# A change to a kernel

A Trainium2 kernel in raw Bass. Each change is traced through the code before it is run; then its result is given, and at the end why.

## The inputs

From the reference program:

~~~python
kernel_name = 'mk_gnn_resnorm_d2_gnn_r8_0cd9f9'
~~~

The reference program's inputs, by name, type and shape:

~~~text
x: float32 [12500, 128]
src: int32 [400000]
dst: int32 [400000]
edge_attr_64: float32 [400000, 64]
edge_weight: float32 [400000]
node_vec: float32 [12500]
L0_gnn_time_w: float32 [32]
L0_gnn_time_b: float32 [32]
L0_gnn_Wq: float32 [128, 128]
L0_gnn_bq: float32 [128]
L0_gnn_Wk: float32 [128, 128]
L0_gnn_bk: float32 [128]
L0_gnn_Wv: float32 [128, 128]
L0_gnn_bv: float32 [128]
L0_gnn_We: float32 [96, 128]
L0_gnn_Wskip: float32 [128, 128]
L0_gnn_bskip: float32 [128]
L1_gnn_W: float32 [128, 128]
L1_gnn_b: float32 [128]
~~~

## The kernel

This version passes the check below. Parts that the changes do not touch are left out, as marked.

~~~python
from contextlib import ExitStack
import numpy as np
import concourse.bass as bass
from concourse import mybir
F32 = mybir.dt.float32
I32 = mybir.dt.int32
BF16 = mybir.dt.bfloat16
ALU = mybir.AluOpType
ACT = mybir.ActivationFunctionType
AX = mybir.AxisListType
P = 128
G = 4
UNROLL0, UNROLL1 = 16, 8
ROUND = 8
BATCH = 2
# ... lines 16 to 31 left out
def build(nc, x, src, dst, attr, weight, node_vec, time_w, time_b, Wq, bq, Wk, bk, Wv, bv, We, Wskip, bskip, W1, b1, out):
    N, C = x.shape
    E, MSG = attr.shape
    TD = time_w.shape[0]
    HEADS, CH = 2, C // 2
    KV = 2 * C + 1
# ... lines 38 to 42 left out
    STEPS = -(-(ST + NB - 1) // UNROLL0) * UNROLL0
# ... lines 44 to 53 left out
    CHUNK = G * UNROLL1
# ... lines 55 to 64 left out
    assert UNROLL0 == 2 * ROUND and ROUND % BATCH == 0 and TILES == (ST - 1) * G + 1
    ctx = ExitStack()
    with ctx:
# ... lines 68 to 90 left out
        We1 = sb("We1", [TD + MSG, C])
        wrow = sb("wrow", [P, TD])
        brow = sb("brow", [P, TD])
# ... lines 94 to 104 left out
        VS = 2 * ROUND
# ... lines 106 to 113 left out
        vR = room(VS * G * HEADS * HB).rearrange("p (s g h c) -> p s g h c", s=VS, g=G, h=HEADS)
        base_of = room(STEPS)
        node_of = room(STEPS)
        turns = room(BATCH * G * TD).rearrange("p (b t) -> p b t", t=TD)
        wv = room(2 * G * HEADS * HB).rearrange("p (s g h c) -> p s g h c", s=2, g=G, h=HEADS)
        qb = room(QS * C).rearrange("p (s c) -> p s c", s=QS)
        took = room(VS * G * 4).rearrange("p (s g a) -> p s g a", s=VS, g=G)
# ... lines 121 to 126 left out
        before = sb("before", [P, 1])
# ... lines 128 to 131 left out
        KS = 8
        kv = sb("kv", [P, KS, G, KV])
        kv_flat = kv[:, :, :, :].rearrange("p s g c -> p (s g c)")
        idx = sb("idx", [P, KS, G], I32)
        feat = sb("feat", [P, KS, G, TD + MSG])
        feat_flat = feat[:, :, :, :].rearrange("p s g c -> p (s g c)")
# ... lines 138 to 144 left out
        featT = featT_all[0:TD + MSG, :, :]
        rel = sb("rel", [P, 2, BATCH * G])
        kve_all = sb("kve", [P, KS * G * C + 4])
# ... lines 148 to 172 left out
        RING_T = 8 * CHUNK
        ring_t = part(RING_T * 4).rearrange("p (t a) -> p t a", a=4)
        taken = part(KS * G * 4).rearrange("p (s g a) -> p s g a", s=KS, g=G)
        in_blk = part(G * P).bitcast(BF16).rearrange("p (k e) -> p k e", k=2)
        rel1 = part(KS * G // 2).bitcast(BF16).rearrange("p (s g) -> p s g", g=G)
        off1 = part(KS * G).rearrange("p (s g) -> p s g", g=G)
        seg_rel = part(2 * SEGMENT * 2).rearrange("p (h b a) -> p h b a", h=2, a=2)
        pick1 = part(2 * G).rearrange("p (s g) -> p s g", g=G)
        assert rest1[0] <= KS * G * KV
# ... lines 182 to 187 left out
        assert MT * 2 * (C + 1) <= KS * G * C + 4 and PER * (ENDS - BEGIN) <= KS * G * C + 4 and PER % MT == 0 and PER % RING1 == 0
        seg_oh = oh_all[:, RING1 * G * P:RING1 * G * P + SEG_OH * SEGMENT * 2 * P].rearrange("p (h b a n) -> p h b a n", h=SEG_OH, b=SEGMENT, a=2)
        assert MT == 4 * SEGMENT and UNROLL1 % (MT // SEGMENT) == 0
        blk_row = feat_flat[:, RING1 * 2 * P:RING1 * 2 * P + KS * G * P // 2].bitcast(BF16).rearrange("p (k e) -> p k e", k=KS)
# ... lines 192 to 246 left out
        featT_ps = banks[1][0:TD + MSG, :]
# ... lines 248 to 260 left out
        s_tdump, s_ndump, s_took, s_gather = sem("s_tdump"), sem("s_ndump"), sems("s_took", ROUND), sems("s_gather", KS)
        s_msg, s_q, s_bc, s_drow = sems("s_msg", KS), sems("s_q", QS), sems("s_bc", QS), sem("s_drow")
        s_oh, s_oht, s_rel0, s_pen, s_gap = sem("s_oh"), sem("s_oht"), sem("s_rel0"), sem("s_pen"), sem("s_gap")
        s_rel, s_arg, s_ang, s_enc, s_feat, s_featc = sem("s_rel"), sem("s_arg"), sem("s_ang"), sem("s_enc"), sem("s_feat"), sem("s_featc")
# ... lines 265 to 297 left out
        def wait(eng, s, value):
            if not isinstance(value, int) or value > 0:
                eng.wait_ge(s, value)
        class Step:
            def __init__(self, i, k, unroll=UNROLL0):
                self.i, self.k, self.unroll = i + k // unroll, k % unroll, unroll
                self.s = unroll * self.i + self.k
            def before(self, n):
                return self.s - n + 1
            def batch(self):
                return self.unroll // BATCH * self.i + self.k // BATCH
            def round(self):
                return self.unroll // ROUND * self.i + self.k // ROUND
            def use(self, slots):
                return self.unroll // slots * self.i + self.k // slots + 1
        LOOPS, LOOPS1 = STEPS // UNROLL0, STEPS1 // UNROLL1
        def Step1(i, k):
            return Step(i, k, UNROLL1)
        def exists(st, steps):
            return not isinstance(st.s, int) or 0 <= st.s < steps
        def encodings(st):
            k = st.k % KS
            return feat[:, k:k + BATCH, :, 0:TD].rearrange("p s g c -> p (s g) c")
        def at(i, k, *stages, steps=STEPS, unroll=UNROLL0):
            for stage_of, ahead in stages:
                if exists(Step(i, k + ahead, unroll), steps):
                    stage_of(Step(i, k + ahead, unroll))
        def first_of(k, ahead, n):
            return (k + ahead) % n == 0
        def near_loop(eng, lo, hi):
            return nc.Fori(lo, hi, engines=(eng.engine,), hint_back_edge=True, head_slot={eng.engine: 0})
        def pipeline(eng, body):
            body(-1)
            body(0)
            with near_loop(eng, 1, LOOPS - 2) as i:
                body(i)
            body(LOOPS - 2)
            body(LOOPS - 1)
        def rounds(eng, body, loops=LOOPS):
            body(0)
            with near_loop(eng, 1, loops - 1) as i:
                body(i)
            body(loops - 1)
        def second(eng, body):
            body(-2, True, False)
            body(-1, True, False)
            body(0, True, False)
            with near_loop(eng, 1, BEGIN - 1) as i:
                body(i, True, False)
            body(BEGIN - 1, True, True)
            body(BEGIN, True, True)
            with near_loop(eng, BEGIN + 1, LOOPS1 - 1) as i:
                body(i, True, True)
            body(LOOPS1 - 1, True, True)
            body(LOOPS1 - 1, False, True)
            with near_loop(eng, LOOPS1, ENDS - 1) as i:
                body(i, False, True)
            body(ENDS - 1, False, True)
        def at1(i, k, *stages):
            for stage_of, ahead in stages:
                st = Step1(i, k + ahead)
                if exists(st, STEPS1):
# ... lines 360 to 393 left out
        def node_rounds(eng, body):
            body(0)
            with eng.Fori(1, FG // 2 - 1) as i:
                body(i)
            body(FG // 2 - 1)
# ... lines 399 to 418 left out
        def _(sp):
# ... lines 420 to 428 left out
            for j, (w, b) in enumerate(((Wq, bq), (Wskip, bskip), (Wk, bk), (Wv, bv))):
                sp.dma_start(W[:, j * C:(j + 1) * C], w).then_inc(s_load, 16)
                sp.dma_start(bias[:, j * C:(j + 1) * C], b.rearrange("(a c) -> a c", a=1).to_broadcast([P, C])).then_inc(s_load, 16)
            sp.dma_start(We1[:, :], We).then_inc(s_load, 16)
            for row, v in ((wrow, time_w), (brow, time_b)):
                sp.dma_start(row[:, :], v.rearrange("(a d) -> a d", a=1).to_broadcast([P, TD])).then_inc(s_load, 16)
            sp.dma_start(W1n[:, :], W1).then_inc(s_load, 16)
            sp.dma_start(b1b[:, :], b1.rearrange("(a c) -> a c", a=1).to_broadcast([P, C])).then_inc(s_load, 16)
# ... lines 437 to 489 left out
            def SpStep(i, k):
                return Step(i, k, ROUND)
            def parity(i):
                return i & 1 if isinstance(i, int) else within(sp.compute_val(i & 1), 1)
            def took_load(st, grp, half, landed=0, formed=0):
                wait(sp, s_took[st.k], landed)
                if st.k == 0:
                    wait(sp, s_rel0, formed)
                slot = half * ROUND + st.k
                if not isinstance(half, int):
                    slot = within(slot, VS - 1)
                sp.dma_start(took[:, bass.ds(slot, 1), :, :].rearrange("p s g a -> p (s g) a"),
                             tables_d[:, bass.ds(grp * G, G), :]).then_inc(s_took[st.k], 16)
            def step_load(st, half, other, landed, formed, freed, rows, walked):
                k, r, n = st.k, st.k % QS, 2 * st.k
                follows = exists(SpStep(st.i + 1, 0), STEPS)
                later, row, rest, blk = several(mybir.EngineType.SP, walk_i[0:1, k, :], E)
                later, grp = within(later, GROUPS - 1), within(blk * -1 + st.s, GROUPS - 1)
                row, rest, blk = within(row, E - P), within(rest, E - G * P), within(blk, NB - 1)
                if k == ROUND - 1 and follows:
                    sp.dma_start(walk_i[:, :, :], walk_d[bass.ds(ROUND * (st.i + 1), ROUND), :].rearrange("(o s) a -> o s a", o=1)).then_inc(s_steps, 16)
                if follows:
                    took_load(SpStep(st.i + 1, k), later, other, landed, formed)
                from_prev = nodes_d[bass.ds(grp * G * P, G * P + 1)].rearrange("(a n) -> a n", a=1).to_broadcast([2, G * P + 1])
                wait(sp, s_feat, st.before(KS))
                sp.dma_start(feat[:, k, 0, TD:TD + MSG], attr[bass.ds(row, P), :]).then_inc(s_msg[k], 16)
                sp.dma_start(feat[:, k, 1:G, TD:TD + MSG],
                             attr[P:E, :][bass.ds(rest, (G - 1) * P), :].rearrange("(g p) c -> p g c", p=P)).then_inc(s_msg[k], 16)
                wait(sp, s_oht, st.before(QS))
                sp.dma_start(node_row_of[:, r, :], nodes_d[1:1 + GROUPS * G * P][bass.ds(grp * (G * P), G * P)].rearrange("(a n) -> a n", a=1)
                             .to_broadcast([P, G * P])).then_inc(s_bc[r], 16)
                wait(sp, s_qg, st.before(QS))
                sp.dma_start(qb[:, r, :], q_d[bass.ds(blk * P, P), :]).then_inc(s_q[r], 16)
                if k == 0:
                    wait(sp, s_pen, freed)
# ... lines 525 to 531 stand in the diff
            def step_loads(i):
                half, other = parity(i), parity(i + 1)
                landed, formed, freed, rows, walked = (v if isinstance(i, int) else sp.compute_val(v) for v in (16 * (i + 1), i, i - 1, 16 * ROUND * i, 16 * (i + 2)))
                for k in range(ROUND):
                    step_load(SpStep(i, k), half, other, landed, formed, freed, rows, walked)
            for k in range(ROUND):
                blk = several(mybir.EngineType.SP, blk_i[0:1, k:k + 1], NB - 1)[0]
                took_load(SpStep(0, k), within(blk * -1 + k, GROUPS - 1), 0)
            rounds(sp, step_loads, STEPS // ROUND)
            sp.wait_ge(s_wv, STEPS)
            sp.wait_ge(s_acc, STEPS)
            def close0_load(g, k):
                sp.dma_start(as_blocks(f_in[k]), rows_of(xs_d, g)).then_inc(s_fin[k], 16)
            close0_load(0, 0)
            close0_load(1, 1)
            with sp.Fori(0, FG // 2 - 1) as i:
                for k in range(2):
                    sp.wait_ge(s_f[k], F_PARTS * i + 4)
                    close0_load(2 * i + k + 2, k)
            def chunk_load(m):
                at = (m & 7) * CHUNK
                if not isinstance(m, int):
                    at = within(sp.compute_val(at), 7 * CHUNK)
                if not isinstance(m, int) or m > 1:
                    sp.wait_ge(s_posw, UNROLL1 * (m - 1) + 1)
                sp.dma_start(ring_t[:, bass.ds(at, CHUNK), :], tables_d[:, bass.ds(m * CHUNK, CHUNK), :]).then_inc(s_chunk, 16)
            def row_load(st):
                wait(sp, s_inblk, st.before(KS))
                sp.dma_start(blk_row[0:NB, st.k, :], blk_d[bass.ds(st.s * (G * P), G * P)].rearrange("(a n) -> a n", a=1)
                             .to_broadcast([NB, G * P])).then_inc(s_msg[st.k], 16)
# ... lines 562 to 569 left out
            def loads1(i, pairs, segs):
                if segs and pairs:
                    done = 16 * G * (UNROLL1 // RING1) * (i - 1)
                    freed = Step1(i, ROWS_AHEAD).before(KS)
# ... lines 574 to 589 left out
            for n in range(KS):
# ... lines 591 to 593 left out
            for n in range(KS, ROWS_AHEAD):
# ... lines 595 to 605 left out
            for n in range(STEPS1, STEPS1 + ROWS_AHEAD - UNROLL1):
                sp.wait_ge(s_msg[n % KS], LOADED + 16 * (n // KS + 1))
            with near_loop(sp, LOOPS1, ENDS) as i:
                loads1(i, False, True)
            def close1_store(g, k):
                sp.wait_ge(s_fdone, FG + g + 1)
                sp.dma_start(rows_of(out, g), as_blocks(f_out[k])).then_inc(s_gout[k], 16)
            with sp.Fori(0, FG // 2 - 1) as i:
                for k in range(2):
                    close1_store(2 * i + k, k)
            close1_store(FG - 2, 0)
            sp.wait_ge(s_fdone, 2 * FG)
            sp.dma_start(out[full:full + (FB - 1) * P, :].rearrange("(j p) c -> p j c", p=P),
                         as_blocks(f_out[1])[:, 0:FB - 1, :]).then_inc(s_gout[1], 16)
            sp.dma_start(out[N - TAIL:N, :], as_blocks(f_out[1])[0:TAIL, FB - 1, :]).then_inc(s_gout[1], 16)
            sp.wait_ge(s_gout[0], 16 * (FG // 2))
            sp.wait_ge(s_gout[1], 16 * (FG // 2) + 16)
        @block.gpsimd
        def _(pool):
            pool.iota(icol_i[:, :], pattern=[[0, 1]], base=0, channel_multiplier=1).then_inc(s_iota, 1)
            pool.iota(istep_i[:, :], pattern=[[1, STEPS]], base=0, channel_multiplier=0).then_inc(s_iota, 1)
            for k in range(2):
                pool.wait_ge(s_nout[k], 48 * (FG // 2))
            def gather_stage(st):
                k, j = st.k % KS, st.k
                pool.wait_ge(s_took[j % ROUND], 16 * st.use(ROUND))
                wait(pool, s_kve, st.before(KS))
                pool.nop(nofuse=True)
# ... lines 634 to 658 stand in the diff
            pool.tensor_copy(ipair, ipair_i).then_inc(s_pair, 1)
            pool.wait_ge(s_pair, 2)
            pool.memset(acc1[:, :], 0.0).then_inc(s_acc1, 1)
            pool.wait_ge(s_acc1, 1)
            pool.wait_ge(s_base1, 1)
            pool.tensor_scalar(place1_i, base1[64:65, :], HEADS * HB / P, None, ALU.mult).then_inc(s_pair, 1)
            pool.wait_ge(s_pair, 3)
            pool.wait_ge(s_left, 2)
            pool.tensor_tensor(ipair[0:1, :], ipair[0:1, :], base1[0:1, :], ALU.subtract).then_inc(s_pair, 1)
            pool.wait_ge(s_pair, 4)
            pool.tensor_scalar(col1_i, ipair[0:1, :], 1.0 / P, None, ALU.mult).then_inc(s_tab1, 1)
            def scatters(i):
                for k in range(UNROLL1):
                    st = Step1(i, k)
                    pool.wait_ge(s_rows, st.s + 1)
                    pool.wait_ge(s_idx1, st.s + 1)
                    pool.nop(nofuse=True)
                    for g in range(G):
                        pool.indirect_dma_start(msg_d, bass.IndirectOffsetOnAxis(ap=idx[:, k, g:g + 1], axis=0),
                                                sum_ring[:, k % RING1, g, :], None).then_inc(s_scat[k % RING1], 16)
            rounds(pool, scatters, LOOPS1)
        @block.tensor
        def _(pe):
            pe.wait_ge(s_ident, 1)
            def table_round(j, k, n):
                pe.wait_ge(s_tc, j + 1)
                wait(pe, s_tw, j - 1)
# ... lines 686 to 692 left out
            for bank, (lo, hi) in zip(WALK_BANKS, chunks(TILES - 1)):
                pe.matmul(bank[:, 0:hi - lo], ident[:, P - 1:P].to_broadcast([P, P]), dst_t[:, lo:hi], start=True, stop=True).then_inc(s_last, 1)
# ... lines 695 to 736 left out
            def feat_stage(st):
                k = st.k % KS
                pe.wait_ge(s_msg[k], 32 * st.use(KS))
                pe.wait_ge(s_enc, st.batch() + 1)
                wait(pe, s_featc, st.s)
                for g in range(G):
                    op = pe.transpose(featT_ps[:, g * P:(g + 1) * P], feat[:, k, g, :], ident[:, :])
                op.then_inc(s_feat, 1)
# ... lines 745 to 773 left out
            def small_stage(st):
# ... lines 775 to 780 left out
                for a, terms in enumerate((((pm[:, end:end + 1], plus),), ((pen[:, 0:1], plus), (ms[:, 0:1], minus)), ((gap[:, end:end + 1], plus),),
                                           ((drow[:, st.k // ROUND, 1:2], plus),))):
                    for j, (col, by) in enumerate(terms):
                        op = pe.matmul(small_ps[:, a * ROWS:(a + 1) * ROWS], col.to_broadcast([ROWS, P]), by, start=(j == 0), stop=(j == len(terms) - 1))
# ... lines 785 to 792 left out
            def body(i):
                for k in range(UNROLL0):
                    if first_of(k, 5, ROUND):
                        at(i, k, (alphaT_stage, 5))
                    at(i, k, (feat_stage, 15), (sum_stage, 1), (q_stage, 14), (e_stage, 15))
                    if first_of(k, 5, ROUND):
                        at(i, k, (small_stage, 5))
                    if first_of(k, 4, ROUND):
                        at(i, k, (newT_stage, 4))
            pipeline(pe, body)
# ... lines 803 to 815 left out
            def row1_stage(st):
                pe.wait_ge(s_rel1, st.s + 1)
                wait(pe, s_woh, st.before(2))
                for g in range(G):
                    op = pe.matmul(banks[(1, 6)[st.k % 2]][:, g * P:(g + 1) * P], rel1[:, st.k, g:g + 1].to_broadcast([P, P]), ident_b[:, :],
# ... lines 821 to 860 left out
        def _(act):
            act.wait_ge(s_const, 2)
            def table_round(j, k, n):
# ... lines 864 to 866 left out
                act.activation(here[:, :, 0].bitcast(I32), found[:, :, 0], ACT.Copy)
                act.activation(here[:, :, 3], found[:, :, 0], ACT.Copy)
                op = act.activation(here[:, :, 1:3], found[:, :, 1:3], ACT.Copy)
                op.then_inc(s_tw, 1)
            table_rounds(act, table_round)
            act.wait_ge(s_lut, 1)
            act.activation(lu_t, banks[2][:, 0:NB], ACT.Copy).then_inc(s_luc, 1)
            act.wait_ge(s_w1t, 1)
            act.activation(W1T[:, :], banks[5][:, 0:C], ACT.Copy).then_inc(s_w1c, 1)
            def turned(i):
                for n in range(2 * FB):
                    b = 2 * FB * i + n
                    act.wait_ge(s_xt, b + 1)
                    wait(act, s_proj, b - 1)
                    act.activation(xT[:, n % 2, :], banks[n % 2][:, 0:P], ACT.Copy).then_inc(s_xtc, 1)
            node_rounds(act, turned)
            def weigh_stage(st):
                n = st.round()
                act.wait_ge(s_ex, n + 1)
                act.wait_ge(s_kve, st.s + 1)
                wait(act, s_agg, st.before(2))
                for g in range(G):
                    for h in range(HEADS):
                        op = act.activation(wv[:, st.k % 2, g, h, :], vR[:, st.k, g, h, :], ACT.Copy,
                                            scale=weights[:, st.k // ROUND, g, st.k % ROUND, h:h + 1])
                op.then_inc(s_wv, 1)
            def featc_stage(st):
                act.wait_ge(s_feat, st.s + 1)
                wait(act, s_e, st.before(2))
                act.activation(featT[:, st.k % 2, :], featT_ps, ACT.Copy).then_inc(s_featc, 1)
            def sine_stage(st):
# ... lines 898 to 903 stand in the diff
                wait(act, s_new, n)
                wait(act, s_small, n)
                act.activation(gap, drow[:, par, 1:G * P + 1], ACT.Identity, scale=-1.0, bias=drow[:, par, 0:1]).then_inc(s_gap, 1)
            def smallc_stage(st):
                n = st.round()
                act.wait_ge(s_small, n + 1)
                wait(act, s_first, n)
                act.activation(small[:, :, :].rearrange("p a r -> p (a r)"), small_ps, ACT.Copy).then_inc(s_smallc, 1)
            def exp_stage(st):
                n = st.round()
                act.wait_ge(s_shift, n + 1)
                wait(act, s_wv, ROUND * (n - 1))
                act.activation(weights[:, st.k // ROUND, :, :, :].rearrange("p g s h -> p (g s h)"), shifted[:, :], ACT.Exp, bias=zero[:, :]).then_inc(s_ex, 1)
            def dropx_stage(st):
                n = st.round()
                act.wait_ge(s_drop, n + 1)
                wait(act, s_keep, 3 * n)
# ... lines 921 to 927 stand in the diff
                    at(i, k, (featc_stage, 15), (weigh_stage, 2), *sines, *gaps, *exps, *smalls)
            act.wait_ge(s_const2, 1)
            act.wait_ge(s_load, 16 * N_LOADS)
            pipeline(act, body)
            def root0(i, k):
                act.wait_ge(s_f[k], F_PARTS * (i + 1) - 1)
                act.activation(std[:, k, :], mv[:, k, :, 1], ACT.Sqrt, bias=eps[:, :]).then_inc(s_fsq, 1)
            def close0(i):
                for k in range(2):
                    root0(i, k)
            close0(0)
            act.wait_ge(s_pblk, len(chunks(PAIRS)))
            for bank, (lo, hi) in zip(WALK_BANKS, chunks(PAIRS)):
                op = act.activation(base1[:, lo:hi], bank[:, 0:hi - lo], ACT.Copy, scale=float(P))
            op.then_inc(s_base1, 1)
            with act.Fori(1, FG // 2) as i:
                close0(i)
            act.wait_ge(s_pblk, len(chunks(PAIRS)) + len(chunks(SEGS)))
            for bank, (lo, hi) in zip(WALK_BANKS, chunks(SEGS)):
                op = act.activation(seg_base[:, lo:hi], bank[:, 0:hi - lo], ACT.Copy, scale=float(-P))
            op.then_inc(s_base1, 1)
            def posw_stage(st):
                act.wait_ge(s_rank, st.s + 1)
                if st.k == 0:
                    act.wait_ge(s_chunk, 16 * (st.i + 1))
                act.activation(ring_t[:, bass.ds(ring_of(st), G), 0], banks[(0, 7)[st.k % 2]][:, 0:G], ACT.Copy).then_inc(s_posw, 1)
            def take1(st):
                cols = values(mybir.EngineType.Activation, col1_i, st, COLS - 1)
                act.wait_ge(s_posw, st.s + 1)
                wait(act, s_idx1, st.before(KS))
                for g in range(G):
                    at = within(cols[g] & (RING_T - 1), RING_T - 1)
                    op = act.activation(taken[:, st.k, g, :], ring_t[:, bass.ds(at, 1), :].rearrange("p t a -> p (t a)"), ACT.Copy)
                op.then_inc(s_take1, 1)
            def rows_out(st):
                act.wait_ge(s_sum, st.s + 1)
                wait(act, s_scat[st.k % RING1], 16 * G * (st.use(RING1) - 1))
                for g in range(G):
                    act.activation(sum_ring[:, st.k % RING1, g, 0:C], banks[2 + st.k % 2][:, g * P:(g + 1) * P], ACT.Copy, scale=taken[:, st.k, g, 2:3])
                act.activation(sum_ring[:, st.k % RING1, :, C], taken[:, st.k, :, 3], ACT.Copy).then_inc(s_rows, 1)
            def off_stage(st):
                act.wait_ge(s_rel1, st.s + 1)
                wait(act, s_pick, st.before(KS))
# ... lines 971 to 990 left out
        def _(dve):
# ... lines 992 to 1011 left out
            dve.tensor_scalar(trash[:, :], irow[:, 0:RING1 * G], float(P), icol[:, 0:1], ALU.mult, ALU.add)
# ... lines 1013 to 1015 left out
            dve.tensor_scalar(minus_id[:, :], ident[0:ROWS, 0:ROWS], -1.0, None, ALU.mult)
# ... lines 1017 to 1025 left out
            dve.tensor_scalar(raw[:, 1, 0:NT * P], raw_i[:, 1, 0:NT * P], FAR, None, ALU.mult)
            dve.tensor_scalar(raw[0:TREST, 1, NT * P:RAW], raw_i[0:TREST, 1, NT * P:RAW], FAR, None, ALU.mult).then_inc(s_far, 1)
            whole, last = (slice(0, P), slice(0, NT * P)), (slice(0, TREST), slice(NT * P, RAW))
            for ps, es in (whole, last):
                op = dve.tensor_scalar(raw[ps, 0, es], raw_i[ps, 0, es], 1.0 / P, -(P - 1) / (2.0 * P), ALU.mult, ALU.add)
# ... lines 1031 to 1036 left out
            for ps, es in (whole, last):
                op = dve.tensor_scalar(row_blk[ps, es], raw[ps, 0, es], MAGIC, None, ALU.subtract)
            op.then_inc(s_hist, 1)
            dve.wait_ge(s_tw, NT + 1)
            dve.tensor_scalar(thr[:, :], icol[:, :], float(P), float(P), ALU.mult, ALU.add).then_inc(s_cmp, 1)
# ... lines 1042 to 1060 left out
            dve.tensor_tensor(istep[:, :], istep[:, :], base_was[:, :], ALU.subtract).then_inc(s_cmp, 1)
# ... lines 1062 to 1064 left out
            dve.tensor_scalar(walk_all[:, :, 1], istep[0:1, :], float(G * P), float(E - P), ALU.mult, ALU.min)
            dve.tensor_scalar(walk_all[:, :, 2], istep[0:1, :], float(G * P), float(E - G * P), ALU.mult, ALU.min)
            dve.tensor_scalar(base_was[:, :], base_was[:, :], float(P), None, ALU.mult).then_inc(s_tab, 1)
            dve.wait_ge(s_load, 16 * N_LOADS)
            dve.tensor_scalar(W[:, 0:C], W[:, 0:C], CH ** -0.5, None, ALU.mult)
            dve.tensor_scalar(bias[:, 0:C], bias[:, 0:C], CH ** -0.5, None, ALU.mult)
            dve.tensor_scalar(wrow[:, :], wrow[:, :], 0.5 / PI, None, ALU.mult)
            dve.tensor_scalar(brow[:, :], brow[:, :], 0.5 / PI, 0.25, ALU.mult, ALU.add).then_inc(s_const2, 1)
# ... lines 1073 to 1090 left out
            dve.tensor_scalar(at_pair[:, :], before1[:, :], icol[:, 0:1], float(P), ALU.add, ALU.mult)
            def halves(out, step, at):
                dve.wait_ge(s_hist, at)
                dve.tensor_scalar(out, out, MAGIC, None, ALU.add).then_inc(s_hist, 1)
                dve.wait_ge(s_hist, at + 1)
                dve.tensor_scalar(out, out, MAGIC, None, ALU.subtract).then_inc(s_hist, 1)
            dve.wait_ge(s_zero, 16 * (4 + -(-NT // PIECE)))
            dve.tensor_scalar(h_lo, srcf_t[:, 0:THIST], 1.0 / P, -(P - 1) / (2.0 * P), ALU.mult, ALU.add).then_inc(s_hist, 1)
            halves(h_lo, P, 4)
            dve.wait_ge(s_hist, 6)
            dve.tensor_scalar(h_hi, h_lo, 1.0 / 16, -7.5 / 16, ALU.mult, ALU.add).then_inc(s_hist, 1)
            halves(h_hi, 16, 7)
            dve.wait_ge(s_hist, 9)
            dve.scalar_tensor_tensor(out=h_lo, in0=h_hi, scalar=-16.0, in1=h_lo, op0=ALU.mult, op1=ALU.add).then_inc(s_hist, 1)
            dve.wait_ge(s_ndump, 16 * NDUMPS)
            dve.wait_ge(s_hist, 10)
            for j in range(H_CHUNKS):
                n = min(P, THIST - j * P)
                wait(dve, s_hmm, j - 1)
                dve.tensor_tensor(h_oh[j % 2][0][:, 0:n, :], h_lo[:, j * P:j * P + n].unsqueeze(2).to_broadcast([P, n, 16]),
                                  irow[:, 0:16].unsqueeze(1).to_broadcast([P, n, 16]), ALU.is_equal)
                dve.tensor_tensor(h_oh[j % 2][1][:, 0:n, :], h_hi[:, j * P:j * P + n].unsqueeze(2).to_broadcast([P, n, 7]),
                                  irow[:, 0:7].unsqueeze(1).to_broadcast([P, n, 7]), ALU.is_equal).then_inc(s_hoh, 1)
# ... lines 1114 to 1118 left out
            dve.tensor_tensor(h_diag, banks[2][:, 0:NT_R * 56].rearrange("p (r t h) -> p r t h", t=8, h=7),
                              h_t.unsqueeze(1).unsqueeze(3).to_broadcast([P, NT_R, 8, 7]), ALU.mult).then_inc(s_hist, 1)
# ... lines 1121 to 1123 left out
            dve.tensor_tensor(h_wide.rearrange("p (n l) -> p n l", l=16), h_sum.rearrange("p r h -> p (r h)").unsqueeze(2).to_broadcast([P, NT_R * 7, 16]),
                              h_l.unsqueeze(1).to_broadcast([P, NT_R * 7, 16]), ALU.mult).then_inc(s_hoh, 1)
# ... lines 1126 to 1131 left out
            own = ident[:, 0:BINS].unsqueeze(1).to_broadcast([P, NT_R, BINS])
            for r in range(NT_R):
                op = dve.tensor_tensor_scan(t_cum[:, r, :], ones[:, 0:BINS], t_cnt[:, r, :], 0.0, ALU.mult, ALU.add)
            op.then_inc(s_hist, 1)
            dve.tensor_tensor(t_mine2, t_cnt, own, ALU.mult).then_inc(s_hist, 1)
            dve.wait_ge(s_hist, 16)
            dve.tensor_tensor(t_mine, t_cum, own, ALU.mult)
            dve.tensor_reduce(h_own, t_mine2, AX.X, ALU.add).then_inc(s_hist, 1)
            dve.wait_ge(s_hist, 17)
            dve.tensor_reduce(h_col, t_mine, AX.X, ALU.add).then_inc(s_hist, 1)
            dve.wait_ge(s_hist, 18)
            dve.tensor_tensor(h_ex, h_col, h_own, ALU.subtract).then_inc(s_hist, 1)
            dve.wait_ge(s_hist, 19)
            dve.tensor_tensor(h_ex[:, 1:NT_R], h_ex[:, 1:NT_R], h_col[:, 0:NT_R - 1], ALU.subtract).then_inc(s_hist, 1)
            dve.wait_ge(s_hist, 20)
            for r, (first, _, _, _) in enumerate(TURNS):
                m = first // CHUNK
                dve.tensor_scalar(jump[:, m:m + 1], h_ex[:, r:r + 1], float(TURNS[r - 1][1] * P) if r else -1.0, None, ALU.add)
            dve.tensor_scalar(h_col, h_col, 1.0 / 256, -127.5 / 256, ALU.mult, ALU.add).then_inc(s_hist, 1)
            halves(h_col, 256, 21)
            dve.wait_ge(s_hist, 23)
            for r in range(NT_R):
                op = dve.tensor_scalar(at_seg[:, r:r + 1], h_col[:, r:r + 1], float(-(-TURNS[r][1] // 2) - 1), icol[:, 0:1], ALU.min, ALU.add)
            op.then_inc(s_hist, 1)
            dve.wait_ge(s_hist, 24)
            dve.tensor_scalar(at_seg[:, :], at_seg[:, :], float(P), None, ALU.mult)
            dve.wait_ge(s_tdump, 16)
            dve.memset(vR[:, :, :, :, CH], 1.0)
            dve.tensor_copy(base_of[:, :], base_was)
# ... lines 1161 to 1166 stand in the diff
                    done = ANG * st.batch()
                    if n:
                        dve.wait_ge(s_ang, done + n)
                    else:
                        dve.wait_ge(s_arg, st.batch() + 1)
                    if n == 0:
                        op = dve.tensor_tensor(a, a, brow[:, :].unsqueeze(1).to_broadcast([P, BATCH * G, TD]), ALU.add)
                    elif n == 1:
                        wait(dve, s_ang, done)
                        op = dve.tensor_scalar(t, a, MAGIC, None, ALU.add)
                    else:
                        op = dve.scalar_tensor_tensor(out=a, in0=t, scalar=MAGIC, in1=a, op0=ALU.subtract, op1=ALU.subtract)
                    op.then_inc(s_ang, 1)
                return stage_of
            def ve_stage(st):
                wait(dve, s_wv, st.before(VS))
                dve.wait_ge(s_e, st.s + 1)
                dve.tensor_tensor(vR[:, st.k, :, :, 0:CH], kv[:, st.k % KS, :, C:2 * C].rearrange("p g (h c) -> p g h c", h=HEADS),
                                  e_ps[st.k % 2][:, :].rearrange("p (g h c) -> p g h c", g=G, h=HEADS), ALU.add)
            def ke_stage(st):
                wait(dve, s_prod, st.before(2))
                dve.tensor_tensor(kR[:, st.k % 2, :, :], kv[:, st.k % KS, :, 0:C],
                                  e_ps[st.k % 2][:, :].rearrange("p (g c) -> p g c", g=G), ALU.add).then_inc(s_kve, 1)
            def onehotT_stage(st):
                r = st.k % QS
                dve.wait_ge(s_bc[r], 16 * st.use(QS))
                wait(dve, s_qg, st.before(QS))
                dve.tensor_scalar(ohT[:, r, :], node_row_of[:, r, :], node_of[:, bass.ds(st.s, 1)], None, ALU.is_equal).then_inc(s_oht, 1)
            def product_stage(st):
# ... lines 1196 to 1198 left out
                dve.tensor_tensor(prod[:, st.k % 2, :], kR[:, st.k % 2, :, :].rearrange("p g c -> p (g c)"), q_ps[st.k % 2][:, :], ALU.mult).then_inc(s_prod, 1)
# ... lines 1200 to 1205 left out
            def rel0_stage(st):
# ... lines 1207 to 1210 left out
                dve.tensor_tensor(rel0[:, par, :, :], took[:, st.k:st.k + ROUND, :, 1],
                                  base_of[:, bass.ds(st.s, ROUND)].unsqueeze(2).to_broadcast([P, ROUND, G]), ALU.subtract).then_inc(s_rel0, 1)
            def onehot_stage(st):
                dve.wait_ge(s_rel0, st.round() + 1)
                wait(dve, s_agg, st.before(QS))
                dve.tensor_tensor(oh[:, st.k % QS, :, :], irow[:, :].unsqueeze(1).to_broadcast([P, G, P]),
                                  rel0[:, st.k // ROUND, st.k % ROUND, :].unsqueeze(2).to_broadcast([P, G, P]), ALU.is_equal).then_inc(s_oh, 1)
            def pen_stage(st):
# ... lines 1219 to 1222 left out
                dve.tensor_tensor(pen[:, 0:G * P], drow[:, par, 0:G * P], drow[:, par, 1:G * P + 1], ALU.subtract).then_inc(s_pen, 1)
# ... lines 1224 to 1251 left out
            def first_stage(st):
# ... lines 1253 to 1255 left out
                dve.tensor_tensor(is_first[:, :].rearrange("p (s h) -> p s h", h=HEADS), of_heads(3),
                                  node_of[:, bass.ds(st.s, ROUND)].unsqueeze(2).to_broadcast([P, ROUND, HEADS]), ALU.is_equal).then_inc(s_first, 1)
            def col_stage(st):
# ... lines 1259 to 1261 left out
                dve.tensor_tensor_reduce(run_junk[:, :], before_of(st)[0:ROWS, :, :].rearrange("p s h -> p (s h)"), ident[0:ROWS, 0:ROWS], 1.0, 0.0,
                                         ALU.mult, ALU.add, run_col[:, :]).then_inc(s_col, 1)
# ... lines 1264 to 1274 left out
            def shift_stage(st):
# ... lines 1276 to 1278 left out
                dve.tensor_tensor(shifted[:, :], alpha[:, st.k // ROUND, :, :, :].rearrange("p g s h -> p (g s h)"), mT_ps, ALU.subtract).then_inc(s_shift, 1)
            def keep_part(j):
                def stage_of(st):
                    n, par = st.round(), st.k // ROUND
                    if j == 0:
                        dve.wait_ge(s_dropx, n + 1)
                        op = dve.tensor_scalar(drop[:, :], drop[:, :], 1.0, 1.0, ALU.min, ALU.subtract)
                    elif j == 1:
                        dve.wait_ge(s_keep, 3 * n + 1)
                        dve.wait_ge(s_first, n + 1)
                        op = dve.tensor_tensor(drop[:, :], drop[:, :], is_first[:, :], ALU.mult)
                    else:
                        dve.wait_ge(s_keep, 3 * n + 2)
                        wait(dve, s_acc, ROUND * (n - 1))
                        op = dve.tensor_scalar(keep[:, par, :], drop[:, :], 1.0, None, ALU.add)
                    op.then_inc(s_keep, 1)
                return stage_of
            def sum_stage(st):
                k, n = st.k, HEADS * (st.k % ROUND)
                blk = blocks[k]
                dve.wait_ge(s_agg, st.s + 1)
                dve.wait_ge(s_keep, 3 * (st.round() + 1))
                wait(dve, s_acc, st.s)
                for h in range(HEADS):
                    here = acc[:, bass.ds(blk * (HEADS * HB) + h * HB, HB)]
                    op = dve.scalar_tensor_tensor(out=here, in0=here, scalar=keep[:, k // ROUND, n + h:n + h + 1], in1=agg_ps[k % 2][:, h * HB:(h + 1) * HB],
                                                  op0=ALU.mult, op1=ALU.add)
                op.then_inc(s_acc, 1)
            blocks = {}
            def block_stage(st):
                blocks[st.k] = several(mybir.EngineType.DVE, blk_i[0:1, bass.ds(st.s, 1)], NB - 1)[0]
            def body(i):
                for k in range(UNROLL0):
# ... lines 1312 to 1317 stand in the diff
                       (sum_stage, 0), *once(8, pen_stage), *once(2, keep_part(0), keep_part(1), keep_part(2)))
            pipeline(dve, body)
            dve.wait_ge(s_acc, STEPS)
            def close0(i):
                for k in range(2):
                    dve.tensor_scalar(den[:, k, :], sums_of(2 * i + k)[:, :, CH], 1e-16, None, ALU.add).then_inc(s_f[k], 1)
                for k in range(2):
                    dve.wait_ge(s_f[k], F_PARTS * i + 1)
                    dve.reciprocal(rden[:, k, :], den[:, k, :]).then_inc(s_f[k], 1)
                for k in range(2):
                    dve.wait_ge(s_f[k], F_PARTS * i + 2)
                    dve.tensor_tensor(f_y[k].rearrange("p (j c) -> p j c", c=CH), sums_of(2 * i + k)[:, :, 0:CH],
                                      rden[:, k, :].unsqueeze(2).to_broadcast([P, FB * HEADS, CH]), ALU.mult).then_inc(s_f[k], 1)
                for k in range(2):
                    dve.wait_ge(s_f[k], F_PARTS * i + 3)
                    dve.wait_ge(s_fin[k], 16 * i + 16)
                    dve.tensor_tensor(f_y[k], f_y[k], f_in[k], ALU.add).then_inc(s_f[k], 1)
                for k in range(2):
                    dve.wait_ge(s_f[k], F_PARTS * i + 4)
                    for j in range(FB):
                        op = dve.bn_stats(stats[:, k, j, :], as_blocks(f_y[k])[:, j, :])
                    op.then_inc(s_f[k], 1)
                for k in range(2):
                    dve.wait_ge(s_f[k], F_PARTS * i + 5)
                    dve.nop(nofuse=True)
                    for j in range(FB):
                        op = dve.bn_aggr(mv[:, k, j, :], stats[:, k, j, :])
                    op.then_inc(s_f[k], 1)
# ... lines 1346 to 1348 left out
                for k in range(2):
                    dve.wait_ge(s_f[k], F_PARTS * i + 7)
                    for j in range(FB):
                        op = dve.tensor_scalar(h_of(2 * i + k)[:, j, :], as_blocks(f_y[k])[:, j, :], mv[:, k, j, 0:1], rstd[:, k, j:j + 1],
                                               ALU.subtract, ALU.mult)
# ... lines 1354 to 1364 left out
            def in_blk_stage(st):
                dve.wait_ge(s_msg[st.k], LOADED + 16 * st.use(KS))
# ... lines 1367 to 1372 left out
            def count_stage(st):
# ... lines 1374 to 1381 left out
                dve.tensor_tensor_scan(ranks[0:NB, st.k % 2, :], ones[0:NB, 0:1].to_broadcast([NB, G * P]), in_blk[0:NB, st.k % 2, :], since,
                                       ALU.mult, ALU.add).then_inc(s_carry, 1)
            def found_stage(st):
                dve.wait_ge(s_carry, st.s + st.i + 1)
                wait(dve, s_rank, st.before(4))
                dve.tensor_tensor(found1[st.k % 4][0:NB, :], ranks[0:NB, st.k % 2, :], in_blk[0:NB, st.k % 2, :], ALU.mult).then_inc(s_pos, 1)
            def rel_stage(st):
                dve.wait_ge(s_take1, st.s + 1)
                dve.tensor_tensor(rel1[:, st.k, :], taken[:, st.k, :, 1], base1[:, bass.ds(G * st.s, G)], ALU.subtract).then_inc(s_rel1, 1)
# ... lines 1391 to 1394 left out
            def pick_stage(st):
# ... lines 1396 to 1398 left out
                dve.scalar_tensor_tensor(out=pick1[:, st.k % 2, :], in0=off1[:, st.k, :], scalar=(P / 2.0) ** 2, in1=trash[:, r:r + G],
                                         op0=ALU.is_gt, op1=ALU.mult).then_inc(s_pick, 1)
# ... lines 1401 to 1408 left out
            def seg_rels(sg):
# ... lines 1410 to 1412 left out
                dve.tensor_tensor(seg_rel[:, sg.half, :, :], mt[:, b:b + SEGMENT, :, C],
                                  seg_base[:, bass.ds(sg.q, SEGMENT)].unsqueeze(2).to_broadcast([P, SEGMENT, 2]), ALU.add).then_inc(s_srel, 1)
            def seg_onehots(sg):
                dve.wait_ge(s_srel, sg.n + 1)
                wait(dve, s_sagg, sg.n - SEG_OH + 1)
                dve.tensor_tensor(seg_oh[:, sg.half, :, :, :].rearrange("p b a n -> p (b a) n"), irow[:, :].unsqueeze(1).to_broadcast([P, 2 * SEGMENT, P]),
                                  seg_rel[:, sg.half, :, :].rearrange("p b a -> p (b a)").unsqueeze(2).to_broadcast([P, 2 * SEGMENT, P]),
# ... lines 1420 to 1453 left out
            dve.tensor_scalar(seg_blk_i[0:1, 0:SEGS], seg_base[32:33, 0:SEGS], -1.0 / P, None, ALU.mult)
# ... lines 1455 to 1462 left out
            def products(g, i, k):
                yb, xin = as_blocks(f_y[k]), h_of(g)
                dve.tensor_tensor(xin, xin, b1b[:, :].unsqueeze(1).to_broadcast([P, FB, C]), ALU.add).then_inc(s_gb, 1)
# ... lines 1466 to 1479 left out
            def normalize(g, i, k):
# ... lines 1481 to 1485 left out
                for j in range(FB):
                    op = dve.tensor_scalar(as_blocks(f_out[k])[:, j, :], as_blocks(f_y[k])[:, j, :], mv[:, k, j, 0:1], rstd[:, k, j:j + 1],
                                           ALU.subtract, ALU.mult)
# ... lines 1489 to 1517 left out
~~~

## The check

Each version is built for the chip and then run in the instruction-level simulator with its race detector on. The run must end, and the outputs must be finite and agree with the reference within bounds. A version can fail by a data race, a semaphore race, a deadlock, NaN or inf, wrong values, a read of memory that it has not written, or a refusal by the build. The simulator fills memory that was never written with NaN and refuses most reads of bytes that still belong to an earlier tile.

## Change 1, to the kernel above

~~~diff
--- before.py
+++ after.py
@@ -525,7 +525,7 @@
                     wait(sp, s_gap, freed)
                     wait(sp, s_drow, rows)
                 if k % BATCH == BATCH - 1:
-                    wait(sp, s_arg, SpStep(st.i, k + 1 + ROUND).batch() - VS // BATCH + 1)
+                    wait(sp, s_rel, SpStep(st.i, k + 1 + ROUND).batch() - VS // BATCH + 1)
                 if k == ROUND - 1 and follows:
                     sp.wait_ge(s_steps, walked)
                 sp.dma_start(drow[n:n + 2, bass.ds(half, 1), :].rearrange("p k e -> p (k e)"), from_prev).then_inc(s_drow, 16)
@@ -634,25 +634,10 @@
                 for g in range(G):
                     pool.indirect_dma_start(kv[:, k, g, :], None, kv_d,
                                             bass.IndirectOffsetOnAxis(ap=took[:, j, g, 0:1].bitcast(I32), axis=0)).then_inc(s_gather[k], 16)
-            def arg_stage(st):
-                k = st.k % KS
-                for j in range(BATCH):
-                    pool.wait_ge(s_gather[k + j], 16 * G * (UNROLL0 // KS * st.i + st.k // KS + 1))
-                r = st.k // BATCH % 2
-                wait(pool, s_arg, st.batch() - 1)
-                pool.tensor_tensor(rel[:, r, :].rearrange("p (s g) -> p s g", g=G), kv[:, k:k + BATCH, :, 2 * C],
-                                   took[:, st.k:st.k + BATCH, :, 2], ALU.subtract).then_inc(s_rel, 1)
-                pool.wait_ge(s_rel, st.batch() + 1)
-                wait(pool, s_feat, st.s + BATCH - KS)
-                pool.tensor_tensor(encodings(st), rel[:, r, :].unsqueeze(2).to_broadcast([P, BATCH * G, TD]),
-                                   wrow[:, :].unsqueeze(1).to_broadcast([P, BATCH * G, TD]), ALU.mult).then_inc(s_arg, 1)
             def gathers(i):
                 for k in range(UNROLL0):
                     at(i, k, (gather_stage, 0))
-                    if k % BATCH == 0:
-                        at(i, k, (arg_stage, -BATCH))
             rounds(pool, gathers)
-            arg_stage(Step(LOOPS - 1, UNROLL0 - BATCH))
             pool.wait_ge(s_acc, STEPS)
             pool.iota(ipair_i, pattern=[[P, PAIRS]], base=0, channel_multiplier=0).then_inc(s_pair, 1)
             pool.wait_ge(s_pair, 1)
@@ -898,6 +883,14 @@
                 act.wait_ge(s_ang, ANG * (st.batch() + 1))
                 enc = encodings(st)
                 act.activation(enc, enc, ACT.Sin, bias=zero[:, :], scale=-2.0 * PI_BELOW).then_inc(s_enc, 1)
+            def arg_stage(st):
+                k = st.k % KS
+                act.wait_ge(s_rel, st.batch() + 1)
+                wait(act, s_feat, st.s + BATCH - KS)
+                for j in range(BATCH):
+                    for g in range(G):
+                        op = act.activation(feat[:, k + j, g, 0:TD], wrow[:, :], ACT.Copy, scale=rel[:, st.k // BATCH % 2, j * G + g:j * G + g + 1])
+                op.then_inc(s_arg, 1)
             def gap_stage(st):
                 n, par = st.round(), st.k // ROUND
                 act.wait_ge(s_drow, 16 * ROUND * (n + 1))
@@ -921,7 +914,7 @@
                 act.activation(drop[:, :], drop[:, :], ACT.Exp, bias=zero[:, :]).then_inc(s_dropx, 1)
             def body(i):
                 for k in range(UNROLL0):
-                    sines = [(sine_stage, 16)] if k % BATCH == 0 else []
+                    sines = [(sine_stage, 16)] if k % BATCH == 0 else [(arg_stage, 17)]
                     gaps = [(gap_stage, 7)] if first_of(k, 7, ROUND) else []
                     smalls = [(smallc_stage, 5)] if first_of(k, 5, ROUND) else []
                     exps = [(exp_stage, 3), (dropx_stage, 3)] if first_of(k, 3, ROUND) else []
@@ -1161,6 +1154,14 @@
             dve.tensor_scalar(node_of[:, :], base_was, icol[:, 0:1], FAR, ALU.add, ALU.mult).then_inc(s_tab, 1)
             dve.wait_ge(s_tab, 2)
             dve.memset(acc[:, :], 0.0)
+            def rel_stage0(st):
+                k = st.k % KS
+                for j in range(BATCH):
+                    dve.wait_ge(s_gather[k + j], 16 * G * (UNROLL0 // KS * st.i + st.k // KS + 1))
+                r = st.k // BATCH % 2
+                wait(dve, s_arg, st.batch() - 1)
+                dve.tensor_tensor(rel[:, r, :].rearrange("p (s g) -> p s g", g=G), kv[:, k:k + BATCH, :, 2 * C],
+                                  took[:, st.k:st.k + BATCH, :, 2], ALU.subtract).then_inc(s_rel, 1)
             def angle(n):
                 def stage_of(st):
                     a, t = encodings(st), turns[:, :, :]
@@ -1312,6 +1313,8 @@
                     turn = [[(angle(n), 16)] if k % BATCH == 0 else [] for n in range(ANG)]
                     def once(ahead, *stages):
                         return [(stage_of, ahead) for stage_of in stages] if first_of(k, ahead, ROUND) else []
+                    if k % BATCH == 0:
+                        at(i, k, (rel_stage0, 18))
                     at(i, k, *turn[0], (ve_stage, 14), *turn[1], (ke_stage, 14), *turn[2], (block_stage, 0), *once(5, forward_stage),
                        (onehotT_stage, 15), *once(5, backward_stage), (product_stage, 13), *once(4, run_stage, first_stage),
                        (onehot_stage, 2), *once(11, rel0_stage), *once(4, col_stage, drop_stage), (alpha_stage, 13), *once(4, new_stage), *once(3, shift_stage),
~~~

### Trace

1. The diff, in order.
 - SP `step_load`: the wait that protects a `took` half before reload moves from `s_arg` to `s_rel`, with the same count.
 - Pool: `arg_stage`, its call at offset `-BATCH`, and the final call `arg_stage(Step(LOOPS - 1, UNROLL0 - BATCH))` go. With them go all Pool increments of `s_rel` and `s_arg`, and Pool's waits on `s_gather`, `s_arg`, `s_rel` and `s_feat`.
 - ACT: a new `arg_stage` reads `rel` and `wrow`, writes `feat[:, k + j, g, 0:TD]`, waits on `s_rel` and `s_feat`, and increments `s_arg`.
 - ACT body: odd `k` now runs `(arg_stage, 17)`; even `k` keeps `(sine_stage, 16)`.
 - DVE: a new `rel_stage0` reads `kv` and `took`, writes `rel`, waits on `s_gather` and `s_arg`, and increments `s_rel`.
 - DVE body: `at(i, k, (rel_stage0, 18))` on even `k`, ahead of everything else in that trip.

2. SP wait. It has k = 1, 3, 5, 7. For i = 0, k = 1, `SpStep(0, 10)` is i = 1, k = 2, so its batch is 4 + 1 = 5, and 5 - 8 + 1 = -2: no wait. For i = 1, k = 7, `SpStep(1, 16)` is i = 3, k = 0, batch 12, threshold 5, so it needs batches 0 to 4 to have been subtracted. The reader of `took[..., 2]` is now the DVE subtraction, which increments `s_rel` on completion. The semaphore is the one attached to that reader. The count presumes that batch b's subtraction is the (b+1)th increment, which step 4 must confirm.

3. Operands of the new instructions. ACT writes fp32 `feat`, reads `wrow` as `[P, TD]`, and takes a `[P, 1]` slice of `rel` as scale; `rel` is `[P, 2, BATCH * G]`, that is [128, 2, 8], and `j * G + g` runs 0 to 7. The Trainium skill states that an ACTIVATE takes scale as an immediate or a per-partition pointer, and `weigh_stage` uses the same form. DVE's subtraction has shapes [P, 2, 4] on all three operands, all in SBUF and starting at partition 0. GpSimd did the same arithmetic before. Nothing here points to a refusal. `wrow` is scaled by DVE before `s_const2`, and ACT has `act.wait_ge(s_const2, 1)` ahead of its pipeline, so that read is ordered.

4. Question: does every batch get a subtraction? The DVE driver is `pipeline`: `body(-1)`, `body(0)`, the loop, `body(LOOPS - 2)`, `body(LOOPS - 1)`. With i = -1 the first even trip is k = 0, and `Step(-1, 18)` gives i = -1 + 18 // 16 = 0, k = 2, s = 2. Next k = 2 gives s = 4, and k = 14 gives i = 1, k = 0, s = 16. Then `body(0)`, k = 0 gives s = 18. The covered steps are 2, 4, ..., 16, 18, and so on. Step 0 would need k = -2 in `body(-1)`, or a `body(-2)`; neither is called. An ahead of 18 exceeds the 16 steps that one prologue body supplies.

5. Is step 0 handled separately? The diff's DVE hunk before the body only defines `rel_stage0`, and the body hunk only adds the `at`. The name is new, so no unchanged line can call it. The hunk offsets agree too: -15, then +8 to -7, then +8 to +1. No hunk is hidden. Batch 0's subtraction is never issued.

6. The same for ACT. In `body(-1)` the first odd trip is k = 1, and `Step(-1, 18)` is again s = 2. The sequence is s = 2, 4, 6, and so on. Batch 0 has no `arg_stage` here either, and Pool's version that began at step 0 has gone. The name `arg_stage` in ACT is local to the new function, and `pipeline(act, body)` has no prologue call beside it.

7. First trips with semaphore values. On DVE, `body(-1)`, k = 0: `rel_stage0` for s = 2 waits `s_gather[2]` and `s_gather[3]` at 16 * 4 * (0 + 0 + 1) = 64. Pool issues the gathers of steps 0 to 7 with no `s_kve` threshold, since `st.before(KS)` is at most 0, so these arrive. `wait(dve, s_arg, 0)` emits nothing. The subtraction writes `rel[:, 1]` and `s_rel` becomes 1.

8. DVE then runs `*turn[0]`: `angle(0)` at `Step(-1, 16)`, s = 0, batch 0. Its line is `dve.wait_ge(s_arg, st.batch() + 1)`, so it needs `s_arg` >= 1. The only producer left in the printed text is ACT's `arg_stage`.

9. ACT, `body(-1)`, k = 0: `featc_stage` at s = -1 and `weigh_stage` at a negative step do not exist. `sine_stage` for s = 0 runs `act.wait_ge(s_ang, ANG * (st.batch() + 1))`, so it needs `s_ang` >= ANG. `s_ang` rises only in DVE's `angle` stages, the first of which is blocked in step 8. ACT's first `arg_stage` comes at k = 1, behind this wait on the same in-order stream.

10. The cycle closes: DVE waits for `s_arg` = 1 from ACT; ACT waits for `s_ang` = ANG from DVE. Even if ACT got past the sine, its first `arg_stage` has batch 1 and waits `s_rel` >= 2, whereas DVE has given 1 and is stopped. Timing changes none of this.

11. Could something else fail before that point? Until the stall, DVE has made one new access: it reads `kv` slots 2 and 3 and `took` slots 2 and 3. Pool waits on `s_took` before each gather, and DVE waits for the gathers' full counts, so the `took` load is ordered through Pool. `rel[:, 1]` has no earlier user. ACT makes no new access at all. PE's `feat_stage` waits `s_enc` >= 1 and stops; Pool's gather of step 8 waits `s_kve` >= 1 and stops; SP stops on `s_feat`. No wrong value reaches an output.

12. Remaining place: the off-by-one counts of `s_rel` and `s_arg` would also mismatch the SP threshold and `wait(dve, s_arg, st.batch() - 1)` later, but those instructions lie beyond the stall.

13. Weighing: the missing batch 0 is certain on every schedule and is met in the first prologue body. Operands look legal, and no race is met ahead of it. The forecast is a hang, with DVE held on `s_arg` >= 1 and ACT on `s_ang` >= ANG.

Verdict before the run: it deadlocks (chance of passing: 2 in 100).

### Result

The version deadlocked.

~~~text
DeadlockException: Deadlock detected!
simulate(): machine quiescent with 45 timeline(s) still parked — deadlock:
  core 0 I-10067: parked on SemWait { wait: SyncWait { sync_type: semaphore, id: 169, ant_name: Some("s_ang"), wait_mode: sem_ge_imm, wait_value: Some(3), wait_reg: None }, receive_overhead_ns: 8 }
  core 0 I-15717: parked on SemWait { wait: SyncWait { sync_type: semaphore, id: 168, ant_name: Some("s_arg"), wait_mode: sem_ge_imm, wait_value: Some(1), wait_reg: None }, receive_overhead_ns: 7 }
[cut]
~~~

## Trying a fix

Steps 4 to 6 found this fault, and steps 8 to 10 match both printed lines: I-15717 waits for `s_arg` at 1, I-10067 for `s_ang` at 3. The remaining timelines are cut. A repair must supply batch 0 on both engines, before `pipeline(dve, body)` and `pipeline(act, body)`.

~~~diff
--- before.py
+++ after.py
@@ -922,4 +922,5 @@
             act.wait_ge(s_const2, 1)
             act.wait_ge(s_load, 16 * N_LOADS)
+            arg_stage(Step(0, 0))
             pipeline(act, body)
             def root0(i, k):
@@ -1320,4 +1321,5 @@
                        (onehot_stage, 2), *once(11, rel0_stage), *once(4, col_stage, drop_stage), (alpha_stage, 13), *once(4, new_stage), *once(3, shift_stage),
                        (sum_stage, 0), *once(8, pen_stage), *once(2, keep_part(0), keep_part(1), keep_part(2)))
+            rel_stage0(Step(0, 0))
             pipeline(dve, body)
             dve.wait_ge(s_acc, STEPS)
~~~

The two calls supply batch 0, so batch b again makes increment b + 1 of `s_rel` and `s_arg`, which the SP threshold and `batch() - 1` presume. At trip t, DVE needs gathers up to step t + 19, hence `s_kve` up to step t + 11; it has already made t + 13. Step 0 needs no `s_feat`. The remaining risk is a hidden limit, such as registers for the new dynamic wait values, or an ordering that rests on left-out lines. A pass is likely. Chance of passing: 85 in 100.

The patched version passed the check.

The pass confirms that batch 0 was all that was missing. The patch cures the fault: it issues that batch on DVE and ACT, keeps the change whole, and shows no overlap given up. Neither hunk was tested alone, and the version was not run on a chip. The cause's "must supply batch 0 on both engines, before `pipeline(dve, body)`" is too narrow: inside `body(-1)`, ahead of DVE's `rel_stage0` for step 2 and of ACT's `sine_stage` for step 0, would serve too.

## Why change 1 failed

By the printed `Step` and `pipeline`, a prologue that starts at `body(-1)` reaches step 0 only for stages with an ahead of at most 16. Before the change, Pool ran `arg_stage` at offset `-BATCH` under `rounds` from `body(0)`, so its first call was step 0.

A chip would hang as well (not run): the code's waits cannot be met, which the Trainium skill's page on debugging hangs names as a usual cause of a hang.

The trace in hindsight. The forecast was right. Step 4 decided it, and steps 8 to 10 closed the cycle. Step 11's "SP stops on `s_feat`" is false: the `s_feat` threshold first reaches 1 at step 8, and there `took_load` comes first and waits `s_rel0` >= 1 (`formed` is 1), which the blocked DVE has not raised. If QS, which is left out, is below 8, `wait(sp, s_oht, st.before(QS))` stops SP earlier still. Step 12 is also wrong to put every mismatched wait beyond the stall, unless QS is below 8: at SP's step 7 the `s_rel` threshold is already 1, and batch 1's increment meets it in place of batch 0's before SP stops at step 8. The pass bears out step 5: nothing else issued step 0.

To carry over. When a stage is moved into a software-pipelined driver with a larger look-ahead, compute the first step index that the first prologue call reaches; with 16 steps per body, an ahead of 18 under `body(-1)` skips step 0, and later stages wait for its semaphore.
